# A change to a kernel

A Trainium2 kernel in raw Bass. Each change is traced through the code before it is run; then its result is given, and at the end why.

## The inputs

From the reference program:

~~~python
kernel_name = 'mk_flamingo_gated_d2_seqx_r8_328ff1'
~~~

The reference program's inputs, by name, type and shape:

~~~text
x: float32 [1, 1024, 128]
ctx_1024: float32 [1, 6404, 128]
mask_Bx1xSxS2_bf1: bool [1, 1, 1024, 6404]
g_xattn: float32 [2]
g_ffn: float32 [2]
L0_xattn_Wq: float32 [128, 128]
L0_xattn_bq: float32 [128]
L0_xattn_Wk: float32 [128, 128]
L0_xattn_bk: float32 [128]
L0_xattn_Wv: float32 [128, 128]
L0_xattn_bv: float32 [128]
L0_xattn_Wo: float32 [128, 128]
L0_xattn_bo: float32 [128]
L0_ffn_gamma: float32 [128]
L0_ffn_beta: float32 [128]
L0_ffn_Wg: float32 [8, 128]
L0_ffn_W1: float32 [8, 128, 512]
L0_ffn_b1: float32 [8, 512]
L0_ffn_W2: float32 [8, 512, 128]
L0_ffn_b2: float32 [8, 128]
L1_xattn_Wv: float32 [128, 128]
L1_xattn_bv: float32 [128]
L1_xattn_Wk: float32 [128, 128]
L1_xattn_bk: float32 [128]
L1_xattn_Wq: float32 [128, 128]
L1_xattn_bq: float32 [128]
L1_xattn_Wo: float32 [128, 128]
L1_xattn_bo: float32 [128]
L1_ffn_W1: float32 [8, 128, 512]
L1_ffn_b1: float32 [8, 512]
L1_ffn_W2: float32 [8, 256, 128]
L1_ffn_b2: float32 [8, 128]
L1_ffn_Wr: float32 [128, 8]
L1_ffn_br: float32 [8]
~~~

## The kernel

This version passes the check below. Parts that the changes do not touch are left out, as marked.

~~~python
from contextlib import ExitStack
import concourse.bass as bass
import numpy as np
from concourse import mybir
F32 = mybir.dt.float32
BF16 = mybir.dt.bfloat16
F8 = mybir.dt.float8e5
U8 = mybir.dt.uint8
U16 = mybir.dt.uint16
I32 = mybir.dt.int32
ALU = mybir.AluOpType
ACT = mybir.ActivationFunctionType
AX = mybir.AxisListType
P = 128
C = 128
H = 16
HD = C // H
TQ = 1024
TK = 6404
QT = TQ // P
NFULL = TK // P
TAIL = TK - NFULL * P
NT = NFULL + 1
HALF = 512
E = 8
# ... lines 26 to 29 left out
PARTS = 3
KR = PARTS * HD
QKR = PARTS * KR
MROW = 96
ROWS_MAX = MROW
ROWS_EXP = MROW + PARTS
VW = HD + 1
QG = 4
QGW = TQ // QG
RING = 3
STEP = 2
NSTEP = -(-NT // STEP)
PSLOTS = 5
EXB = 3
# ... lines 44 to 50 stand in the diff
STEPS_OF_3 = (5, 10, 15)
MXU = NT + 3
def mx_steps(ahead):
    steps, t = [], AHEAD
    for s in range(NSTEP - len(ENDING)):
        n = 3 if s in STEPS_OF_3 else 2
        steps.append([("max", t + i) for i in range(n)] + ["out"] * (s == STEP_OUT))
        t += n
    assert t == NT
    return steps + [[u for u in step if ahead or isinstance(u, str)] for step in ENDING]
P_FIVES = NT - 4 * (-NT % 5)
def p_slot(t):
    return t % 5 if t < P_FIVES else (t - P_FIVES) % 4
def p_before(t):
# ... lines 65 to 71 stand in the diff
    with ExitStack() as ctx:
        def sb(name, shape, dt=F32):
            return ctx.enter_context(nc.sbuf_tensor(name, shape, dt))
        sems = {}
        def sem(name):
            if name not in sems:
                sems[name] = ctx.enter_context(nc.semaphore(name))
            return sems[name]
# ... lines 80 to 82 left out
        ps = ctx.enter_context(nc.psum_tensor("ps", [P, 8, HALF], F32))
        def flat3(t):
            return t[:, :, :].rearrange("p a b -> p (a b)")
        ctx_t = sb("ctx_t", [P, TK])
        w1_1 = ctx_t[:, 0:E * FF].rearrange("p (e f) -> p e f", e=E)
        w2_1 = ctx_t[:, E * FF:E * FF + E * 2 * C].rearrange("p (e t d) -> p e t d", e=E, t=2)
        k_ring = sb("k_ring", [P, RING * TK], BF16)
        q_ring = sb("q_ring", [P, RING * TQ], BF16)
        gate_bc = k_ring[:, 0:E * TQ * 2].bitcast(F32).rearrange("p (e q) -> p e q", e=E)
        v_all = sb("v_all", [P, NT, H, VW])
# ... lines 93 to 100 stand in the diff
        w1_0 = big[:, 0:E * FF].rearrange("p (e f) -> p e f", e=E)
        w2_0 = big[:, E * FF:2 * E * FF].rearrange("p (e t d) -> p e t d", e=E, t=4)
        mask_n = big[:, :].bitcast(F8).rearrange("p (t q) -> p t q", t=NT)
        spare = big[:, 2 * E * FF:]
        k_f = spare[:, 0:2 * HALF].rearrange("p (a w) -> p a w", a=2)
        k_rest = spare[:, 2 * HALF:4 * HALF].rearrange("p (a w) -> p a w", a=2)
        k_st = spare[:, 4 * HALF:7 * HALF].bitcast(BF16).rearrange("p (a b w) -> p a b w", a=2, b=PARTS)
# ... lines 108 to 113 left out
        x_sb = sb("x_sb", [P, QT, C])
        o_all = sb("o_all", [P, QT, (H + 1) * HD])
# ... lines 116 to 120 left out
        w_att = sb("w_att", [P, 2, 4, C])
        b_col = sb("b_col", [P, 2, 2])
        b_row = sb("b_row", [P, 2, 2, C])
# ... lines 124 to 134 left out
        ones_b = sb("ones_b", [P, QGW], BF16)
        rank = sb("rank", [P, E])
        st = sb("st", [P, QT, 6])
        mv = sb("mv", [P, QT, 2])
        var_e = sb("var_e", [P, QT])
        std = sb("std", [P, QT])
# ... lines 141 to 147 stand in the diff
        def mx(slot):
            return ps[:, 2 * slot:2 * slot + 2, :]
        def flat(ap):
# ... lines 151 to 157 stand in the diff
        LAST = LAST2 + MXU - AHEAD
        MX_OUT = sum(len(u) for u in mx_steps(True)[:STEP_OUT + 1])
        def wait_apart(eng, name, s, value, apart=True):
            eng.wait_ge(s, value)
            if apart and not isinstance(value, int):
                eng.sem_inc(sem(f"{name}_apart"), 1)
        block = ctx.enter_context(nc.Block())
# ... lines 165 to 179 stand in the diff
                    sp.dma_start(w_gate[:, l, :], a[f"w_gate{l}"]).then_inc(sem("small_in"), 16)
                    sp.dma_start(b1_col[:, l, :], a[f"b1_{l}"]).then_inc(sem("small_in"), 16)
                    sp.dma_start(b2_sb[:, l, :], a[f"b2_{l}"]).then_inc(sem("small_in"), 16)
                for n, w in enumerate(("gamma", "beta")):
                    sp.dma_start(gb_row[:, n, :], a[w].partition_broadcast(P)).then_inc(sem("small_in"), 16)
                sp.dma_start(br_row[:, :], a["br"].partition_broadcast(P)).then_inc(sem("small_in"), 16)
# ... lines 186 to 188 left out
            def store_k(l):
                for c in range(NCH):
                    sp.wait_ge(sem(f"k_split{l}"), c + 1)
                    sp.dma_start(k_parts[l][:, :, HALF * c:HALF * c + chunk_w[c]],
                                 k_st[:, c % 2, :, 0:chunk_w[c]]).then_inc(sem(f"k_stored{l}_{c % 2}"), 16)
            def store_q(l):
                for half in range(2):
                    sp.wait_ge(sem(f"q_split{l}"), half + 1)
                    for b in range(PARTS):
                        for d in range(PARTS):
                            sp.dma_start(q_rows[l].rearrange("h b d a w -> b a h d w")[b, d][:, :, HALF * half:HALF * half + HALF],
# ... lines 200 to 212 stand in the diff
                with sp.If(sp.value_load(flag[0:1, 0:1], min_val=0, max_val=1) > 0):
# ... lines 214 to 224 stand in the diff
                def place(w):
                    return h % RING * w if isinstance(h, int) else sp.snap((h % RING) * w)
                koff, qoff = place(TK), place(TQ)
                if not isinstance(h, int):
                    wait_apart(sp, "sp", sem(f"scored{l}"), h * (2 * NT) - (RING - 1) * 2 * NT)
                for b in range(PARTS):
                    sp.dma_start(k_ring[b * KR:(b + 1) * KR, bass.ds(koff, TK)],
                                 k_parts[l][bass.ds(h * HD, HD)].rearrange("d a w -> (d a) w")
                                 ).then_inc(sem(f"head_in{l}"), 16)
# ... lines 234 to 246 stand in the diff
            def spread_gates(l):
                sp.wait_ge(sem(f"gate_t{l}"), 1)
                sp.dma_start(gate_rows[l], gate_t[:, :]).then_inc(sem(f"gate_out{l}"), 16)
                sp.wait_ge(sem(f"gate_out{l}"), 16)
# ... lines 251 to 261 stand in the diff
            sp.wait_ge(sem("k_proj1"), NCH)
            sp.dma_start(w1_1, a["w1_1"].rearrange("e d f -> d e f")).then_inc(sem("experts_in1"), 16)
            sp.dma_start(w2_1.rearrange("p e t d -> p (e t) d"),
# ... lines 265 to 271 left out
            sp.dma_start(out.rearrange("(t p) c -> p t c", p=P), x_sb[:, :, :]).then_inc(sem("out_stored"), 16)
            sp.wait_ge(sem("out_stored"), 16)
        @block.gpsimd
        def _(pool):
            chain = [0]
            def link(ins):
                chain[0] += 1
                ins.then_inc(sem("pool_chain"), 1)
                pool.wait_ge(sem("pool_chain"), chain[0])
            def constants():
                link(nc.gpsimd.memset(ident_f[:, :], 0.0))
                nc.gpsimd.affine_select(out=ident_f[:, :], in_=ident_f[:, :], compare_op=ALU.not_equal, fill=1.0,
# ... lines 284 to 310 stand in the diff
                    for n, (_, t1) in enumerate(V_CHUNKS):
# ... lines 312 to 338 stand in the diff
            def turned(tag, bank, dst):
                act.wait_ge(sem(f"turned_{tag}"), 2)
                A(dst, flat(ps[:, bank:bank + 2, :]), ACT.Identity).then_inc(sem(f"copied_{tag}"), 1)
            def project_q(l):
                turned(f"q{l}", 4, x_t)
                act.wait_ge(sem(f"k_split{l}"), NCH)
                act.wait_ge(sem(f"k_stored{l}_0"), 16 * (-(-NCH // 2)))
                act.wait_ge(sem(f"k_stored{l}_1"), 16 * (NCH // 2))
                for half in range(2):
# ... lines 348 to 362 stand in the diff
                A(o_raw[:, :], ps[:, 7, 0:QGW], ACT.Identity).then_inc(sem(f"o_raw{l}"), 1)
            def exp_head(l, h, out_unit):
                for t in range(NT):
                    k = width(t)
                    act.wait_ge(sem(f"pv_done{l}"), h * NT + (NT + p_before(t) + 1))
                    for half in range(2):
                        u = 2 * t + half
                        act.wait_ge(sem(f"scored{l}"), h * (2 * NT) + (u + 1))
# ... lines 371 to 384 left out
            def gates_turned(l):
                act.wait_ge(sem(f"gate_turned{l}"), 1)
                A(gate_t[:, :], flat(ps[0:E, 2:4, :]), ACT.Identity).then_inc(sem(f"gate_t{l}"), 1)
            def experts0():
                for u in range(E * 2 * 4):
                    e, t = u // 8, u % 4
                    act.wait_ge(sem("hidden0"), u + 1)
                    if u >= 4:
                        act.wait_ge(sem("gated0"), u - 3)
                    A(h_ring[:, u % 4, :], ps[:, u % 4, :], ACT.Gelu_apprx_tanh,
                      bias=b1_col[:, 0, e * 4 + t:e * 4 + t + 1]).then_inc(sem("act_done0"), 1)
            def experts1():
                for u in range(E * 2):
                    e = u // 2
                    act.wait_ge(sem("hidden1"), 4 * u + 2)
                    for t in range(2):
                        if u >= 2:
                            act.wait_ge(sem("gated1"), 2 * (u - 2) + t + 1)
                        A(h_ring[:, 2 * (u % 2) + t, :], ps[:, t, :], ACT.Silu,
                          bias=b1_col[:, 1, e * 4 + t:e * 4 + t + 1]).then_inc(sem("act_done1"), 1)
            def y_out(l):
                act.wait_ge(sem(f"down{l}"), 2 * E * (4, 2)[l])
# ... lines 407 to 420 stand in the diff
            gates(0)
            gates_turned(0)
            experts0()
# ... lines 424 to 435 left out
        def _(dve):
            V = nc.vector
            chain = [0]
            def link(ins):
                chain[0] += 1
                ins.then_inc(sem("dve_chain"), 1)
                dve.wait_ge(sem("dve_chain"), chain[0])
            def note(ins):
                chain[0] += 1
                ins.then_inc(sem("dve_chain"), 1)
            def settle():
                dve.wait_ge(sem("dve_chain"), chain[0])
            def layer_norm(tag, src, dst, done=None):
# ... lines 449 to 454 left out
                V.tensor_scalar(var_e[:, :], mv[:, :, 1], EPS, None, ALU.add).then_inc(sem(f"var_{tag}"), 1)
                dve.wait_ge(sem(f"std_{tag}"), 1)
                link(V.reciprocal(r_std[:, :], std[:, :]))
                for t in range(QT):
                    ins = V.tensor_scalar(dst[:, t, :], src[:, t, :], mv[:, t, 0:1], r_std[:, t:t + 1],
                                          ALU.subtract, ALU.mult)
                    ins.then_inc(sem(done), 1) if done else note(ins)
                settle()
            def split(f, parts, rest, w):
# ... lines 464 to 483 stand in the diff
                    split(q_f[:, half, :], k_st[:, half, :, :], k_rest[:, half, :], HALF).then_inc(sem(f"q_split{l}"), 1)
            def max_tile(l, h, unit, t, slot):
                k = width(t)
                dve.wait_ge(sem(f"mx_filled{l}"), unit + 1)
                if t >= 2:
                    dve.wait_ge(sem(f"mx_done{l}"), unit - 1)
                    V.tensor_tensor(m_run[0:k, t % 2, :], flat(mx(slot)[0:k]), m_run[0:k, t % 2, :], ALU.max
                                    ).then_inc(sem(f"mx_done{l}"), 1)
                else:
                    if not (isinstance(h, int) and h == 0):
                        dve.wait_ge(sem(f"m_joined{l}"), h)
                    V.tensor_copy(m_run[:, t, :], flat(mx(slot))).then_inc(sem(f"mx_done{l}"), 1)
            def join(l, unit):
                dve.wait_ge(sem(f"mx_done{l}"), unit + 1)
                V.tensor_tensor(m_join, m_run[:, 0, :], m_run[:, 1, :], ALU.max).then_inc(sem(f"m_joined{l}"), 1)
            def reduce_max(l, h, unit, slot):
                dve.wait_ge(sem(f"mx_filled{l}"), unit + 1)
                V.tensor_reduce(m_neg[:, 0, :], flat(mx(slot)).rearrange("p (t k) -> p t k", k=P), AX.X, ALU.max,
                                negate=True).then_inc(sem(f"mx_done{l}"), 1)
                dve.wait_ge(sem(f"mx_done{l}"), unit + 1)
                V.tensor_copy(m_pad[:, :, MROW], m_neg[:, 0, :]).then_inc(sem(f"m_split{l}"), 1)
# ... lines 505 to 511 left out
            def set_rows(l, h, unit, slot):
                dve.wait_ge(sem(f"mx_filled{l}"), unit + 1)
                V.tensor_copy(q_ring[MROW:MROW + PARTS, bass.ds((h % RING) * TQ, TQ)],
                              ps[MROW:MROW + PARTS, 2 * slot, :].bitcast(BF16)).then_inc(sem(f"mx_done{l}"), 1)
            def o_norm(l, h, base, slot):
                o = mx(slot)[:, 0, 0:2 * P].rearrange("p (c g d) -> p c g d", c=2, g=QG)
                dve.wait_ge(sem(f"mx_filled{l}"), base + 1)
                V.reciprocal(r_den[:, :].rearrange("p (c g) -> p c g", c=2), o[:, :, :, HD]).then_inc(sem(f"r_den{l}"), 1)
                dve.wait_ge(sem(f"r_den{l}"), h + 1)
                V.tensor_tensor(o_all[:, :, bass.ds(h * HD, HD)].rearrange("p (g c) d -> p c g d", c=2), o[:, :, :, 0:HD],
                                r_den[:, :].rearrange("p (c g o) -> p c g o", c=2, o=1).broadcast_to([P, 2, QG, HD]),
                                ALU.mult).then_inc(sem(f"mx_done{l}"), 1)
            def one_unit(l, h, kind, unit, slot):
                if kind == "out":
                    o_norm(l, h, unit, slot)
                elif kind == "turn":
                    reduce_max(l, h + 1, unit, slot)
                elif kind == "rows":
                    set_rows(l, h + 1, unit, slot)
                else:
                    what, t = kind
                    max_tile(l, h + (1 if what == "max" else 2), unit, t, slot)
# ... lines 534 to 541 stand in the diff
                    base = dve.snap(h * MXU)
                    for j, kind in enumerate(k for step in mx_steps(True) for k in step):
                        one_unit(l, h, kind, base + (FIRST + j), j % 2)
                for j, kind in enumerate(k for step in mx_steps(False) for k in step):
# ... lines 546 to 559 stand in the diff
                dve.wait_ge(sem("g_tanh"), 1)
                dve.wait_ge(sem(f"o_proj{l}"), 2)
                bias = b_row[:, l, 1:2, :].broadcast_to([P, QT, C])
                V.tensor_tensor(x_ln[:, :, :], flat(ps[:, 2:4, :]).rearrange("p (t c) -> p t c", c=C), bias, ALU.add
# ... lines 564 to 567 left out
            def top_two(l):
# ... lines 569 to 574 left out
                dve.wait_ge(sem("rank"), E + 3)
# ... lines 576 to 618 left out
                                    ALU.mult).then_inc(sem("gated0"), 1)
            def gate_experts1():
                for u in range(E * 2):
# ... lines 622 to 625 left out
                    for t in range(2):
# ... lines 627 to 631 left out
                        V.scalar_tensor_tensor(out=hg_ring[:, n % 8, :], in0=ps[:, 2 + t, :],
                                               scalar=b1_col[:, 1, e * 4 + 2 + t:e * 4 + 3 + t], in1=h_ring[:, slot, :],
                                               op0=ALU.add, op1=ALU.mult).then_inc(sem("glu1"), 1)
# ... lines 635 to 637 left out
            def ffn_out(l):
# ... lines 639 to 643 left out
                V.scalar_tensor_tensor(out=flat(x_sb), in0=y, scalar=g_tanh[:, 2 + l:3 + l], in1=flat(x_sb),
                                       op0=ALU.mult, op1=ALU.add).then_inc(sem(f"ffn_done{l}" if l == 0 else "x_final"), 1)
            def turn_mask():
                dve.wait_ge(sem("flag_ready"), 1)
                with dve.If(dve.value_load(flag[0:1, 0:1], min_val=0, max_val=1) > 0):
                    dve.wait_ge(sem("q_stored1"), 16 * 18)
                    V.memset(big[:, NFULL * TQ // 4:], 0.0).then_inc(sem("mask_tail"), 1)
                    for c in range(NFULL // MCH + 1):
                        dve.wait_ge(sem("mask_again"), 16 * (c + 1))
# ... lines 653 to 669 stand in the diff
            link(V.tensor_tensor(x_n[:, :, :], x_n[:, :, :], gb_row[:, 0:1, :].broadcast_to([P, QT, C]), ALU.mult))
# ... lines 671 to 676 stand in the diff
            queries(1)
            turn_mask()
            maxima(1)
            attention_out(1)
            layer_norm("f1", x_sb, x_n, "xn_f1")
            top_two(1)
            gate_experts1()
# ... lines 684 to 710 stand in the diff
                    mm = pe.transpose(ps[:, bank + t // 4, P * (t % 4):P * (t % 4) + P], src(t), ident_f[:, :])
                    if t % 4 == 3:
                        mm.then_inc(sem(f"turned_{tag}"), 1)
            def queries(l):
                turn(f"q{l}", lambda t: x_n[:, t, :], 4, f"xn_q{l}", QT)
# ... lines 716 to 728 left out
            def max_tile(l, unit, slot, koff, qoff, t, masked):
                if not (isinstance(unit, int) and unit < 2):
                    wait_apart(pe, "pe", sem(f"mx_done{l}"), unit - 1, masked or t == NT - 1)
                for half in range(2):
                    mm = score(mx(slot)[:, half, :], koff, qoff, t, half, ROWS_MAX, masked)
                mm.then_inc(sem(f"mx_filled{l}"), 1)
            def turn_max(l, h, unit, slot):
                pe.wait_ge(sem(f"mx_done{l}"), unit - 1)
                pe.wait_ge(sem(f"m_joined{l}"), h + 1)
                for t in range(QT):
                    mm = pe.transpose(mx(slot)[:, t // 4, P * (t % 4):P * (t % 4) + P], m_join[:, P * t:P * t + P], ident_f[:, :])
                mm.then_inc(sem(f"mx_filled{l}"), 1)
            def turn_rows(l, h, unit, slot):
                pe.wait_ge(sem(f"mx_done{l}"), unit - 1)
                pe.wait_ge(sem(f"m_split{l}"), h * 4 + 4)
                rows = ps[:, 2 * slot, :].bitcast(BF16)
                for t in range(QT):
                    mm = pe.transpose(rows[:, P * t:P * t + P], m_pad[:, t, :], ident_b[:, :])
                mm.then_inc(sem(f"mx_filled{l}"), 1)
            def turn_out(l, h, unit, slot):
                pe.wait_ge(sem(f"mx_done{l}"), unit - 1)
                pe.wait_ge(sem(f"o_raw{l}"), h + 1)
                for c in range(2):
                    mm = pe.transpose(mx(slot)[:, 0, P * c:P * c + P], o_raw[:, P * c:P * c + P], ident_f[:, :])
# ... lines 753 to 757 left out
            def weigh(l, h, t):
# ... lines 759 to 761 left out
                for n, (t0, _) in enumerate(V_CHUNKS):
                    if t == t0:
                        pe.wait_ge(sem(f"v_head{l}"), h * len(V_CHUNKS) + (n + 1))
                wait_apart(pe, "pe", sem(f"exp_done{l}"), h * (2 * NT) + (2 * t + 2 + EXB), t == NT - 1)
                for g in range(QG):
                    mm = pe.matmul(ps[32 * g:32 * g + VW, 7, 0:QGW], v_head[0:k, t, :], probs[0:k, p_slot(t), QGW * g:QGW * g + QGW],
                                   start=(t == 0), stop=(t == NT - 1))
                mm.then_inc(sem(f"pv_done{l}"), 1)
            def place(n, w):
                return n % RING * w if isinstance(n, int) else pe.snap((n % RING) * w)
            def one_unit(l, h, kind, unit, slot, at, masked):
                if kind == "out":
                    turn_out(l, h, unit, slot)
                elif kind == "turn":
                    turn_max(l, h + 1, unit, slot)
                elif kind == "rows":
                    turn_rows(l, h + 1, unit, slot)
                else:
# ... lines 780 to 786 stand in the diff
                for s in range(NSTEP):
                    scores = list(range(2 * STEP * s, min(2 * STEP * (s + 1), 2 * NT)))
                    if ("next", 0) in steps[s]:
                        pe.wait_ge(sem(f"head_in{l}"), h * 64 + 192)
                    exp_unit(l, h, *at[0], scores.pop(0), masked)
                    for kind in (steps[s] + [None] * 2)[:2]:
                        if scores:
                            exp_unit(l, h, *at[0], scores.pop(0), masked)
# ... lines 795 to 800 stand in the diff
                        weigh(l, h, t)
                    for kind in steps[s][2:]:
                        one_unit(l, h, kind, base + j, j % 2, at[1:], masked)
                        j += 1
                for t in range(STEP * (NSTEP - 1), NT):
# ... lines 806 to 823 stand in the diff
                                   start=True, stop=True)
                    if t % 4 == 3:
                        mm.then_inc(sem(f"o_proj{l}"), 1)
            def gating(l):
                turn(f"f{l}", lambda t: x_n[:, t, :], 0, f"xn_f{l}", (1, QT)[l])
                pe.wait_ge(sem(f"copied_f{l}"), 1)
                pe.wait_ge(sem("small_in"), SMALL_IN)
                for t in range(QT):
                    mm = pe.matmul(ps[:, 7, E * t:E * t + E], x_t[:, P * t:P * t + P], w_gate[:, l, :], start=True, stop=True)
                mm.then_inc(sem(f"logits{l}"), 1)
            def turn_gates(l):
                pe.wait_ge(sem(f"gates{l}"), 1)
                for t in range(QT):
                    mm = pe.transpose(ps[0:E, 2 + t // 4, P * (t % 4):P * (t % 4) + P], ga[:, 4, t, :], ident_f[:, :])
                mm.then_inc(sem(f"gate_turned{l}"), 1)
            def experts(l):
# ... lines 840 to 858 left out
                def down(u):
                    e, half = u // 2, u % 2
                    for t in range(nd):
                        n = nd * u + t
                        pe.wait_ge(sem(f"gated{l}"), n + 1)
                        mm = pe.matmul(ps[:, 4 + half, :], w2[:, e, t, :], hg_ring[:, n % 8, :],
                                       start=False, stop=(e == E - 1 and t == nd - 1))
                        mm.then_inc(sem(f"down{l}"), 1)
# ... lines 867 to 871 left out
                down(2 * E - 1)
            def y_out(l):
                pe.wait_ge(sem(f"y_t{l}"), 1)
                for t in range(QT):
                    mm = pe.transpose(ps[:, t // 4, P * (t % 4):P * (t % 4) + P], y_t[:, P * t:P * t + P], ident_f[:, :])
# ... lines 877 to 891 stand in the diff
            queries(1)
            pe.wait_ge(sem("flag_ready"), 1)
            with pe.If(pe.value_load(flag[0:1, 0:1], min_val=0, max_val=1) > 0):
                pe.wait_ge(sem("mask_turned"), NFULL // MCH + 1)
# ... lines 896 to 902 left out
def kernel(x, ctx_1024, mask_Bx1xSxS2_bf1, g_xattn, g_ffn, **w):
# ... lines 904 to 915 left out
    for l in range(2):
        for n in "qkvo":
            arrays[f"w{n}{l}"] = lay(np.asarray(w[f"L{l}_xattn_W{n}"]).T)
            bias = np.asarray(w[f"L{l}_xattn_b{n}"])
# ... lines 920 to 930 left out
~~~

## The check

Each version is built for the chip and then run in the instruction-level simulator with its race detector on. The run must end, and the outputs must be finite and agree with the reference within bounds. A version can fail by a data race, a semaphore race, a deadlock, NaN or inf, wrong values, a read of memory that it has not written, or a refusal by the build. The simulator fills memory that was never written with NaN and refuses most reads of bytes that still belong to an earlier tile.

## Change 1, to the kernel above

~~~diff
--- before.py
+++ after.py
@@ -44,7 +44,7 @@
 V_CHUNKS = [(0, 12), (12, 24), (24, 36), (36, NT)]
 AHEAD = 8
 ENDING = [[("next", 0)], ["turn", ("next", 1)], [("next", 2), ("next", 3)], ["rows", ("next", 4), ("next", 5)],
-          [("next", 6), ("next", 7)], []]
+          [("next", 6)], [("next", 7)]]
 ENDING_UNITS = sum(ENDING, [])
 AFTER_ROWS = len(ENDING_UNITS) - 1 - ENDING_UNITS.index("rows")
 STEP_OUT = 1
@@ -65,7 +65,7 @@
     return max(u for u in range(-NT, t) if p_slot(u % NT) == p_slot(t))
 assert MXU % 2 == 0 and AHEAD % 2 == 0 and 2 * NT % EXB == 0
 assert P_FIVES % 5 == 0 and (NT - P_FIVES) % 4 == 0 and all(t - p_before(t) >= 4 for t in range(NT))
-MCH = 10
+MCH = 5
 def width(t):
     return P if t < NFULL else TAIL
 def block_kernel(nc, a, out):
@@ -93,8 +93,8 @@
         v_head = sb("v_head", [P, NT, VW])
         probs = sb("probs", [P, PSLOTS + 1, TQ])
         m_join = probs[:, PSLOTS, :]
-        mask_stage = probs[:, 0:3, :].rearrange("p a b -> p (a b)")[:, 0:MCH * TQ // 4].bitcast(U8)
-        mask_junk = probs[:, 3:6, :].rearrange("p a b -> p (a b)")[:, 0:MCH * TQ // 4].bitcast(BF16)
+        mask_stage = [flat3(probs)[:, n * MCH * TQ // 4:(n + 1) * MCH * TQ // 4].bitcast(U8) for n in range(2)]
+        mask_junk = flat3(probs)[:, 3 * TQ:3 * TQ + MCH * TQ // 4].bitcast(BF16)
         h_ring = probs[:, 0:2, :].rearrange("p a (b c) -> p (a b) c", b=2)
         hg_ring = probs[:, 2:6, :].rearrange("p a (b c) -> p (a b) c", b=2)
         big = sb("big", [P, NT * TQ // 4])
@@ -141,7 +141,7 @@
         r_std = sb("r_std", [P, QT])
         ga = sb("ga", [P, 6, QT, E])
         gs = sb("gs", [P, 6, QT])
-        m_sum = sb("m_sum", [P, 8])
+        m_sum = sb("m_sum", [P, NFULL // MCH + 1])
         m_tot = sb("m_tot", [P, 1])
         flag_f = sb("flag_f", [1, 1])
         flag = sb("flag", [1, 1], I32)
@@ -151,7 +151,8 @@
             return ap.rearrange("p a b -> p (a b)")
         NCH = -(-TK // HALF)
         chunk_w = [min(HALF, TK - HALF * c) for c in range(NCH)]
-        ATT_IN, SMALL_IN = 16 * 16, 16 * 9
+        CTX_CHUNKS = [(0, 2 * HALF), (2 * HALF, 6 * HALF), (6 * HALF, TK)]
+        ATT_IN, SMALL_IN = 8 * 16, 16 * 9
         FIRST = NT + len(ENDING_UNITS)
         LOOP = H - 2
         LAST2 = FIRST + MXU * LOOP
@@ -165,15 +166,17 @@
         @block.sync
         def _(sp):
             def setup():
-                for l in range(2):
+                def attention_weights(l):
                     for n, w in enumerate("qkvo"):
-                        sp.dma_start(w_att[:, l, n, :], a[f"w{w}{l}"]).then_inc(sem("att_w_in"), 16)
+                        sp.dma_start(w_att[:, l, n, :], a[f"w{w}{l}"]).then_inc(sem(f"att_w_in{l}"), 16)
                     for n, w in enumerate("qk"):
-                        sp.dma_start(b_col[:, l, n:n + 1], a[f"b{w}{l}"]).then_inc(sem("att_w_in"), 16)
+                        sp.dma_start(b_col[:, l, n:n + 1], a[f"b{w}{l}"]).then_inc(sem(f"att_w_in{l}"), 16)
                     for n, w in enumerate("vo"):
-                        sp.dma_start(b_row[:, l, n, :], a[f"b{w}{l}"].partition_broadcast(P)).then_inc(sem("att_w_in"), 16)
-                for c0, c1 in ((0, 2048), (2048, TK)):
+                        sp.dma_start(b_row[:, l, n, :], a[f"b{w}{l}"].partition_broadcast(P)).then_inc(sem(f"att_w_in{l}"), 16)
+                attention_weights(0)
+                for c0, c1 in CTX_CHUNKS:
                     sp.dma_start(ctx_t[:, c0:c1], a["ctx_t"][:, c0:c1]).then_inc(sem(f"ctx_in{c0}"), 16)
+                attention_weights(1)
                 sp.dma_start(g_raw[:, 0:2], a["g_xattn"].partition_broadcast(P)).then_inc(sem("g_in"), 16)
                 sp.dma_start(g_raw[:, 2:4], a["g_ffn"].partition_broadcast(P)).then_inc(sem("g_in"), 16)
                 for l in range(2):
@@ -200,13 +203,13 @@
                                          k_st[:, half, b, :]).then_inc(sem(f"q_stored{l}"), 16)
             def check_mask():
                 for c in range(NFULL // MCH):
-                    if c:
-                        sp.wait_ge(sem("mask_summed"), c)
-                    sp.dma_start(mask_stage.rearrange("p (t q) -> p t q", q=TQ),
+                    if c > 1:
+                        sp.wait_ge(sem("mask_summed"), c - 1)
+                    sp.dma_start(mask_stage[c % 2].rearrange("p (t q) -> p t q", q=TQ),
                                  a["mask_t"][c * MCH * P:(c + 1) * MCH * P, :].rearrange("(t p) q -> p t q", p=P)
-                                 ).then_inc(sem("mask_in"), 16)
-                sp.wait_ge(sem("mask_summed"), NFULL // MCH)
-                sp.dma_start(mask_stage[0:TAIL, 0:TQ], a["mask_t"][NFULL * P:TK, :]).then_inc(sem("mask_in"), 16)
+                                 ).then_inc(sem(f"mask_in{c % 2}"), 16)
+                sp.wait_ge(sem("mask_summed"), NFULL // MCH - 1)
+                sp.dma_start(mask_stage[0][0:TAIL, 0:TQ], a["mask_t"][NFULL * P:TK, :]).then_inc(sem("mask_in0"), 16)
             def build_mask():
                 sp.wait_ge(sem("flag_ready"), 1)
                 sp.wait_ge(sem("ffn_done0"), 1)
@@ -214,11 +217,11 @@
                     for c in range(NFULL // MCH):
                         if c:
                             sp.wait_ge(sem("mask_turned"), c)
-                        sp.dma_start(mask_stage.rearrange("p (t q) -> p t q", q=TQ),
+                        sp.dma_start(mask_stage[0].rearrange("p (t q) -> p t q", q=TQ),
                                      a["mask_t"][c * MCH * P:(c + 1) * MCH * P, :].rearrange("(t p) q -> p t q", p=P)
                                      ).then_inc(sem("mask_again"), 16)
                     sp.wait_ge(sem("mask_turned"), NFULL // MCH)
-                    sp.dma_start(mask_stage[0:TAIL, 0:TQ], a["mask_t"][NFULL * P:TK, :]).then_inc(sem("mask_again"), 16)
+                    sp.dma_start(mask_stage[0][0:TAIL, 0:TQ], a["mask_t"][NFULL * P:TK, :]).then_inc(sem("mask_again"), 16)
                 with sp.Else():
                     sp.nop()
             def load_head(l, h):
@@ -234,13 +237,15 @@
                 sp.dma_start(q_ring[0:QKR, bass.ds(qoff, TQ)],
                              q_rows[l][bass.ds(h, 1)].rearrange("h b d a w -> (h b d a) w")).then_inc(sem(f"head_in{l}"), 16)
             def load_heads(l):
-                sp.wait_ge(sem("ring_set"), 2 * (l + 1))
+                sp.wait_ge(sem("ring_set"), 3 + 2 * l)
                 sp.wait_ge(sem(f"k_stored{l}_0"), 16 * (-(-NCH // 2)))
                 sp.wait_ge(sem(f"k_stored{l}_1"), 16 * (NCH // 2))
                 sp.wait_ge(sem(f"q_stored{l}"), 16 * 18)
                 for h in range(RING):
                     load_head(l, h)
                     sp.wait_ge(sem(f"head_in{l}"), 64 * (h + 1))
+                if l == 0:
+                    check_mask()
                 with sp.Fori(RING, H) as h:
                     load_head(l, h)
                     wait_apart(sp, "sp", sem(f"head_in{l}"), 64 * h + 64)
@@ -251,11 +256,10 @@
                 for e in range(E):
                     sp.dma_start(gate_bc[:, e, :], gate_rows[l][e:e + 1, :].rearrange("e q -> (e q)").partition_broadcast(P)
                                  ).then_inc(sem(f"gate_bc{l}_{e}"), 16)
+            sp.dma_start(x_sb[:, :, :], a["x"].rearrange("(t p) c -> p t c", p=P)).then_inc(sem("x_in"), 16)
             setup()
-            sp.dma_start(x_sb[:, :, :], a["x"].rearrange("(t p) c -> p t c", p=P)).then_inc(sem("x_in"), 16)
             store_k(0)
             store_q(0)
-            check_mask()
             load_heads(0)
             store_k(1)
             sp.wait_ge(sem("v_proj1"), NCH)
@@ -284,27 +288,21 @@
                                         base=0, pattern=[[-1, P]], channel_multiplier=1).then_inc(sem("ident"), 1)
                 pool.wait_ge(sem("ident"), 1)
                 nc.gpsimd.tensor_copy(ident_b[:, :], ident_f[:, :]).then_inc(sem("ident"), 1)
-                link(nc.gpsimd.memset(v_all[:, :, :, :], 1.0))
-                nc.gpsimd.memset(ones_b[:, :], 1.0).then_inc(sem("v_ones"), 1)
+                nc.gpsimd.memset(ones_b[:, :], 1.0).then_inc(sem("ones_set"), 1)
                 for e in range(E):
                     nc.gpsimd.memset(rank[:, e:e + 1], float(E - e)).then_inc(sem("rank"), 1)
                 nc.gpsimd.memset(ones_f[:, :], 1.0).then_inc(sem("rank"), 1)
                 nc.gpsimd.memset(m_pad[:, :, :], 0.0).then_inc(sem("rank"), 1)
                 nc.gpsimd.tensor_scalar(neg_i[:, :], ident_f[:, :], MASKED, 0.0, ALU.mult, ALU.add).then_inc(sem("rank"), 1)
                 pool.wait_ge(sem("rank"), E + 3)
-            def set_ring(l):
-                nc.gpsimd.memset(q_ring[2 * 32:MROW, :], 0.0).then_inc(sem("ring_z"), 1)
-                pool.wait_ge(sem("ring_z"), l + 1)
-                nc.gpsimd.memset(k_ring[2 * 32:MROW, :], 0.0).then_inc(sem("ring_set"), 1)
-                pool.wait_ge(sem("ring_set"), 2 * l + 1)
-                nc.gpsimd.memset(k_ring[MROW:P, :], 1.0).then_inc(sem("ring_set"), 1)
-                pool.wait_ge(sem("ring_set"), 2 * l + 2)
             def v_chunk(l, h, n):
                 t0, t1 = V_CHUNKS[n]
                 nc.gpsimd.tensor_copy(v_head[:, t0:t1, :], v_all[:, t0:t1, bass.ds(h, 1), :].rearrange("p t o d -> p t (o d)")
                                       ).then_inc(sem(f"v_head{l}"), 1)
             def v_heads(l):
                 pool.wait_ge(sem(f"v_set{l}"), NCH + 1)
+                if l == 0:
+                    pool.wait_ge(sem("v_init"), 2)
                 for n in range(len(V_CHUNKS)):
                     v_chunk(l, 0, n)
                 with pool.Fori(1, H) as h:
@@ -312,27 +310,29 @@
                         pool.wait_ge(sem(f"pv_done{l}"), h * NT + t1)
                         v_chunk(l, h, n)
             constants()
-            set_ring(0)
             v_heads(0)
             pool.wait_ge(sem("v_head0"), H * len(V_CHUNKS))
-            pool.wait_ge(sem("ffn_done0"), 1)
-            set_ring(1)
             v_heads(1)
         @block.scalar
         def _(act):
             A = nc.scalar.activation
-            def project_k(l):
-                if l:
-                    act.wait_ge(sem("q_split0"), 2)
-                    act.wait_ge(sem("q_stored0"), 16 * 18)
+            def project_k():
                 for c in range(NCH):
                     w = chunk_w[c]
-                    act.wait_ge(sem(f"k_proj{l}"), c + 1)
+                    act.wait_ge(sem("k_proj0"), c + 1)
                     if c >= 2:
-                        act.wait_ge(sem(f"k_split{l}"), c - 1)
-                        act.wait_ge(sem(f"k_stored{l}_{c % 2}"), 16 * (c // 2))
-                    A(k_f[:, c % 2, 0:w], ps[:, c % 2, 0:w], ACT.Identity, bias=b_col[:, l, 1:2]).then_inc(sem(f"k_evac{l}"), 1)
-                    A(k_st[:, c % 2, 0, 0:w], ps[:, c % 2, 0:w], ACT.Identity, bias=b_col[:, l, 1:2]).then_inc(sem(f"k_evac{l}"), 1)
+                        act.wait_ge(sem("k_split0"), c - 1)
+                        act.wait_ge(sem(f"k_stored0_{c % 2}"), 16 * (c // 2))
+                    A(k_f[:, c % 2, 0:w], ps[:, c % 2, 0:w], ACT.Identity, bias=b_col[:, 0, 1:2]).then_inc(sem("k_evac0"), 1)
+                    A(k_st[:, c % 2, 0, 0:w], ps[:, c % 2, 0:w], ACT.Identity, bias=b_col[:, 0, 1:2]).then_inc(sem("k_evac0"), 1)
+            def set_v(c):
+                n = min(4, NFULL - 4 * c)
+                act.wait_ge(sem("v_proj0"), c + 1)
+                bank = ps[:, 4 + c % 4, :].rearrange("p (t h d) -> p t h d", t=4, h=H)
+                A(v_all[:, 4 * c:4 * c + n, :, 0:HD], bank[:, 0:n], ACT.Identity).then_inc(sem("v_set0"), 1)
+                if c == NCH - 1:
+                    act.wait_ge(sem("v_init"), 2)
+                    A(v_all[0:TAIL, NFULL:NT, :, 0:HD], bank[0:TAIL, n:n + 1], ACT.Identity).then_inc(sem("v_set0"), 1)
             def std_of(tag):
                 act.wait_ge(sem(f"var_{tag}"), 1)
                 A(std[:, :], var_e[:, :], ACT.Sqrt).then_inc(sem(f"std_{tag}"), 1)
@@ -348,15 +348,13 @@
                     act.wait_ge(sem(f"q_proj{l}"), half + 1)
                     A(q_f[:, half, :], ps[:, 6 + half, :], ACT.Identity, bias=b_col[:, l, 0:1]).then_inc(sem(f"q_evac{l}"), 1)
                     A(k_st[:, half, 0, :], ps[:, 6 + half, :], ACT.Identity, bias=b_col[:, l, 0:1]).then_inc(sem(f"q_evac{l}"), 1)
-            def sum_mask():
-                for c in range(NFULL // MCH + 1):
-                    act.wait_ge(sem("mask_in"), 16 * (c + 1))
-                    rows, n = (P, MCH * TQ // 2) if c < NFULL // MCH else (TAIL, TQ // 2)
-                    if c:
-                        act.wait_ge(sem("mask_summed"), c)
-                    A(mask_junk[0:rows, 0:n], mask_stage[0:rows, 0:2 * n].bitcast(U16), ACT.Copy,
-                      accum_out=m_sum[0:rows, c:c + 1]).then_inc(sem("mask_summed"), 1)
-                act.wait_ge(sem("mask_summed"), NFULL // MCH + 1)
+            def sum_mask(c):
+                act.wait_ge(sem(f"mask_in{c % 2}"), 16 * (c // 2 + 1))
+                rows, n = (P, MCH * TQ // 2) if c < NFULL // MCH else (TAIL, TQ // 2)
+                if c:
+                    act.wait_ge(sem("mask_summed"), c)
+                A(mask_junk[0:rows, 0:n], mask_stage[c % 2][0:rows, 0:2 * n].bitcast(U16), ACT.Copy,
+                  accum_out=m_sum[0:rows, c:c + 1]).then_inc(sem("mask_summed"), 1)
             def evacuate(l, h, out_unit):
                 act.wait_ge(sem(f"pv_done{l}"), h * NT + NT)
                 act.wait_ge(sem(f"mx_filled{l}"), out_unit)
@@ -407,14 +405,17 @@
                 A(y_t, flat(ps[:, 4:6, :]), ACT.Identity).then_inc(sem(f"y_t{l}"), 1)
             act.wait_ge(sem("g_in"), 32)
             A(g_tanh[:, :], g_raw[:, :], ACT.Tanh).then_inc(sem("g_tanh"), 1)
-            act.wait_ge(sem("att_w_in"), ATT_IN)
+            act.wait_ge(sem("att_w_in0"), ATT_IN)
             std_of("q0")
-            project_k(0)
+            project_k()
             project_q(0)
-            sum_mask()
+            for c in range(NCH):
+                set_v(c)
+                if c < NFULL // MCH + 1:
+                    sum_mask(c)
+            act.wait_ge(sem("mask_summed"), NFULL // MCH + 1)
             exp_all(0)
             turned("o0", 0, x_t)
-            project_k(1)
             std_of("f0")
             std_of("g0")
             turned("f0", 0, x_t)
@@ -464,20 +465,37 @@
                 link(V.tensor_tensor(rest[:, 0:w], f[:, 0:w], parts[:, 0, 0:w], ALU.subtract))
                 link(V.tensor_copy(parts[:, 1, 0:w], rest[:, 0:w]))
                 return V.tensor_tensor(parts[:, 2, 0:w], rest[:, 0:w], parts[:, 1, 0:w], ALU.subtract)
-            def keys_values(l):
-                dve.wait_ge(sem("v_ones"), 1)
+            def split_keys():
                 for c in range(NCH):
-                    dve.wait_ge(sem(f"k_evac{l}"), 2 * (c + 1))
-                    split(k_f[:, c % 2, :], k_st[:, c % 2, :, :], k_rest[:, c % 2, :], chunk_w[c]).then_inc(sem(f"k_split{l}"), 1)
-                    dve.wait_ge(sem(f"v_proj{l}"), c + 1)
+                    dve.wait_ge(sem("k_evac0"), 2 * (c + 1))
+                    split(k_f[:, c % 2, :], k_st[:, c % 2, :, :], k_rest[:, c % 2, :], chunk_w[c]).then_inc(sem("k_split0"), 1)
+            def next_keys_values():
+                dve.wait_ge(sem("v_head0"), H * len(V_CHUNKS))
+                dve.wait_ge(sem("q_stored0"), 16 * 18)
+                dve.wait_ge(sem("att_w_in1"), ATT_IN)
+                for c in range(NCH):
+                    w = chunk_w[c]
+                    dve.wait_ge(sem("k_proj1"), c + 1)
+                    if c >= 2:
+                        dve.wait_ge(sem(f"k_stored1_{c % 2}"), 16 * (c // 2))
+                    for dst in (k_f[:, c % 2, 0:w], k_st[:, c % 2, 0, 0:w]):
+                        ins = V.tensor_scalar(dst, ps[:, c % 2, 0:w], b_col[:, 1, 1:2], None, ALU.add)
+                        ins.then_inc(sem("k_evac1"), 1)
+                    dve.wait_ge(sem("k_evac1"), 2 * (c + 1))
+                    split(k_f[:, c % 2, :], k_st[:, c % 2, :, :], k_rest[:, c % 2, :], w).then_inc(sem("k_split1"), 1)
                     n = min(4, NFULL - 4 * c)
-                    def add_bias(rows, t0, n, b0):
-                        src = ps[0:rows, 2 + c % 2, b0 * P:(b0 + n) * P].rearrange("p (t h d) -> p t h d", t=n, h=H)
-                        bias = b_row[0:rows, l, 0, :].rearrange("p (t h d) -> p t h d", t=1, h=H).broadcast_to([rows, n, H, HD])
-                        return V.tensor_tensor(v_all[0:rows, t0:t0 + n, :, 0:HD], src, bias, ALU.add)
-                    add_bias(P, 4 * c, n, 0).then_inc(sem(f"v_set{l}"), 1)
+                    dve.wait_ge(sem("v_proj1"), c + 1)
+                    bank = ps[:, 2 + c % 2, :].rearrange("p (t h d) -> p t h d", t=4, h=H)
+                    V.tensor_copy(v_all[:, 4 * c:4 * c + n, :, 0:HD], bank[:, 0:n]).then_inc(sem("v_set1"), 1)
                     if c == NCH - 1:
-                        add_bias(TAIL, NFULL, 1, n).then_inc(sem(f"v_set{l}"), 1)
+                        V.tensor_copy(v_all[0:TAIL, NFULL:NT, :, 0:HD], bank[0:TAIL, n:n + 1]).then_inc(sem("v_set1"), 1)
+            def set_ring(l):
+                if l == 0:
+                    V.memset(q_ring[2 * 32:MROW, :], 0.0).then_inc(sem("ring_set"), 1)
+                else:
+                    dve.wait_ge(sem("gated0"), 2 * E * 4)
+                V.memset(k_ring[2 * 32:MROW, :], 0.0).then_inc(sem("ring_set"), 1)
+                V.memset(k_ring[MROW:P, :], 1.0).then_inc(sem("ring_set"), 1)
             def queries(l):
                 for half in range(2):
                     dve.wait_ge(sem(f"q_evac{l}"), 2 * (half + 1))
@@ -534,8 +552,7 @@
                     if t == NT - 1:
                         join(l, unit)
             def maxima(l):
-                if l == 0:
-                    dve.wait_ge(sem("mask_summed"), NFULL // MCH + 1)
+                dve.wait_ge(sem("rank"), E + 3)
                 for unit, kind in enumerate([("max", t) for t in range(NT)] + ENDING_UNITS):
                     one_unit(l, -1, kind, unit, (unit + FIRST) % 2)
                 with dve.Fori(0, LOOP) as h:
@@ -546,14 +563,20 @@
                     one_unit(l, H - 2, kind, LAST2 + j, j % 2)
                 o_norm(l, H - 1, LAST, 0)
                 dve.wait_ge(sem(f"mx_done{l}"), LAST + 1)
+                if l == 0:
+                    next_keys_values()
                 o_norm(l, H, LAST + 1, 1)
+                dve.wait_ge(sem(f"mx_done{l}"), LAST + 2)
+                V.tensor_tensor(o_all[:, :, HD:HD + C], o_all[:, :, HD:HD + C], b_row[:, l, 0:1, :].broadcast_to([P, QT, C]),
+                                ALU.add).then_inc(sem(f"o_biased{l}"), 1)
             def attention_out(l):
                 if l == 0:
                     dve.wait_ge(sem("mask_summed"), NFULL // MCH + 1)
-                    link(V.tensor_scalar(m_sum[:, 0:5], m_sum[:, 0:5], -257.0 * MCH * TQ / 2, None, ALU.add))
-                    link(V.tensor_scalar(m_sum[0:TAIL, 5:6], m_sum[0:TAIL, 5:6], -257.0 * TQ / 2, None, ALU.add))
-                    link(V.tensor_reduce(m_tot[:, :], m_sum[:, 0:5], AX.X, ALU.add))
-                    V.tensor_tensor(m_tot[0:TAIL, :], m_tot[0:TAIL, :], m_sum[0:TAIL, 5:6], ALU.add).then_inc(sem("mask_tot"), 1)
+                    n = NFULL // MCH
+                    link(V.tensor_scalar(m_sum[:, 0:n], m_sum[:, 0:n], -257.0 * MCH * TQ / 2, None, ALU.add))
+                    link(V.tensor_scalar(m_sum[0:TAIL, n:n + 1], m_sum[0:TAIL, n:n + 1], -257.0 * TQ / 2, None, ALU.add))
+                    link(V.tensor_reduce(m_tot[:, :], m_sum[:, 0:n], AX.X, ALU.add))
+                    V.tensor_tensor(m_tot[0:TAIL, :], m_tot[0:TAIL, :], m_sum[0:TAIL, n:n + 1], ALU.add).then_inc(sem("mask_tot"), 1)
                     dve.wait_ge(sem("mask_all"), 1)
                     link(V.tensor_scalar(flag_f[:, :], ps[0:1, 7, 0:1], -0.5, None, ALU.is_lt))
                     V.tensor_copy(flag[:, :], flag_f[:, :]).then_inc(sem("flag_ready"), 1)
@@ -653,17 +676,19 @@
                         rows, n = (P, MCH) if c < NFULL // MCH else (TAIL, 1)
                         dve.wait_ge(sem("mask_tail"), 1)
                         V.tensor_scalar(mask_n[0:rows, c * MCH:c * MCH + n, :],
-                                        mask_stage[0:rows, 0:n * TQ].rearrange("p (t q) -> p t q", t=n), -1.0, 1.0,
+                                        mask_stage[0][0:rows, 0:n * TQ].rearrange("p (t q) -> p t q", t=n), -1.0, 1.0,
                                         ALU.mult, ALU.add, saturate=False).then_inc(sem("mask_turned"), 1)
                 with dve.Else():
                     dve.nop()
+            V.memset(v_all[:, :, :, HD:VW], 1.0).then_inc(sem("v_init"), 1)
+            V.memset(v_all[:, NFULL:NT, :, 0:HD], 0.0).then_inc(sem("v_init"), 1)
+            set_ring(0)
             dve.wait_ge(sem("x_in"), 16)
             layer_norm("q0", x_sb, x_n, "xn_q0")
-            keys_values(0)
+            split_keys()
             queries(0)
             maxima(0)
             attention_out(0)
-            keys_values(1)
             dve.wait_ge(sem("small_in"), SMALL_IN)
             layer_norm("f0", x_sb, x_ln)
             layer_norm("g0", x_ln, x_n)
@@ -671,6 +696,7 @@
             V.tensor_tensor(x_n[:, :, :], x_n[:, :, :], gb_row[:, 1:2, :].broadcast_to([P, QT, C]), ALU.add).then_inc(sem("xn_f0"), 1)
             top_two(0)
             gate_experts0()
+            set_ring(1)
             ffn_out(0)
             dve.wait_ge(sem("ffn_done0"), 1)
             layer_norm("q1", x_sb, x_n, "xn_q1")
@@ -684,27 +710,23 @@
             ffn_out(1)
         @block.tensor
         def _(pe):
-            def keys_values(l):
-                pe.wait_ge(sem("att_w_in"), ATT_IN)
-                pe.wait_ge(sem("ctx_in0"), 16)
-                for c in range(NCH):
-                    if c == 3:
-                        pe.wait_ge(sem("ctx_in2048"), 16)
-                    if c >= 2:
-                        pe.wait_ge(sem(f"k_evac{l}"), 2 * (c - 1))
-                    w = chunk_w[c]
-                    pe.matmul(ps[:, c % 2, 0:w], w_att[:, l, 1, :], ctx_t[:, HALF * c:HALF * c + w],
-                              start=True, stop=True).then_inc(sem(f"k_proj{l}"), 1)
-                    if c == 0 and l:
-                        pe.wait_ge(sem("att_added0"), 1)
-                    if c >= 2:
-                        pe.wait_ge(sem(f"v_set{l}"), c - 1)
-                    for j in range(4):
-                        t = 4 * c + j
-                        if t < NT:
-                            mm = pe.matmul(ps[0:width(t), 2 + c % 2, P * j:P * j + P], ctx_t[:, P * t:P * t + width(t)],
-                                           w_att[:, l, 2, :], start=True, stop=True)
-                    mm.then_inc(sem(f"v_proj{l}"), 1)
+            def keys(l, c):
+                w = chunk_w[c]
+                if l == 0:
+                    for c0, _ in CTX_CHUNKS:
+                        if c * HALF == c0:
+                            pe.wait_ge(sem(f"ctx_in{c0}"), 16)
+                if c >= 2:
+                    pe.wait_ge(sem(f"k_evac{l}"), 2 * (c - 1))
+                pe.matmul(ps[:, c % 2, 0:w], w_att[:, l, 1, :], ctx_t[:, HALF * c:HALF * c + w],
+                          start=True, stop=True).then_inc(sem(f"k_proj{l}"), 1)
+            def values(l, c, bank, banks):
+                if c >= banks:
+                    pe.wait_ge(sem(f"v_set{l}"), c - banks + 1)
+                for t in range(4 * c, min(4 * c + 4, NT)):
+                    mm = pe.matmul(ps[0:width(t), bank + c % banks, P * (t % 4):P * (t % 4) + P],
+                                   ctx_t[:, P * t:P * t + width(t)], w_att[:, l, 2, :], start=True, stop=True)
+                mm.then_inc(sem(f"v_proj{l}"), 1)
             def turn(tag, src, bank, after, n):
                 pe.wait_ge(sem(after), n)
                 for t in range(QT):
@@ -780,7 +802,7 @@
                     what, t = kind
                     koff, qoff = at[0 if what == "max" else 1]
                     max_tile(l, unit, slot, koff, qoff, t, masked)
-            def head(l, h, base, masked, steps):
+            def head(l, h, base, masked, steps, keys_values=False):
                 at = [(place(h + n, TK), place(h + n, TQ)) for n in range(3)]
                 wait_apart(pe, "pe", sem(f"mx_done{l}"), base - AFTER_ROWS if not isinstance(h, int) or h < H - 1 else base, masked)
                 j = 0
@@ -795,6 +817,13 @@
                         if kind:
                             one_unit(l, h, kind, base + j, j % 2, at[1:], masked)
                             j += 1
+                    if keys_values and (s == 1 or s and s % 2 == 0):
+                        c = s // 2
+                        if c == 0:
+                            pe.wait_ge(sem("att_w_in1"), ATT_IN)
+                            pe.wait_ge(sem("mx_done0"), LAST + 1)
+                        keys(1, c)
+                        values(1, c, 2, 2)
                     for u in scores:
                         exp_unit(l, h, *at[0], u, masked)
                     for t in range(STEP * (s - 1), STEP * s) if s else ():
@@ -806,18 +835,24 @@
                     weigh(l, h, t)
             def attention(l, masked):
                 pe.wait_ge(sem(f"head_in{l}"), 64)
-                pe.matmul(ps[:, 7, 0:QGW], ones_b[:, 0:P], ones_b[:, 0:QGW], start=True, stop=True).then_inc(sem(f"pv_done{l}"), NT)
                 for unit, kind in enumerate([("max", t) for t in range(NT)] + ENDING_UNITS):
                     if kind == ("next", 0):
                         pe.wait_ge(sem(f"head_in{l}"), 128)
                     one_unit(l, -1, kind, unit, (unit + FIRST) % 2, [(0, 0), (TK, TQ)], masked)
+                    if l == 0 and unit % 4 == 3 and unit // 4 < NCH:
+                        values(0, unit // 4, 4, 4)
+                if l == 0:
+                    pe.wait_ge(sem("v_set0"), NCH + 1)
+                pe.matmul(ps[:, 7, 0:QGW], ones_b[:, 0:P], ones_b[:, 0:QGW], start=True, stop=True).then_inc(sem(f"pv_done{l}"), NT)
                 with pe.Fori(0, LOOP) as h:
                     head(l, h, pe.snap(h * MXU + FIRST), masked, mx_steps(True))
                 head(l, H - 2, LAST2, masked, mx_steps(False))
-                head(l, H - 1, LAST, masked, [["out"] if s == 1 else [] for s in range(NSTEP)])
+                head(l, H - 1, LAST, masked, [["out"] if s == 1 else [] for s in range(NSTEP)], l == 0)
+                if l == 0:
+                    pe.wait_ge(sem("v_set1"), NCH + 1)
                 turn_out(l, H, LAST + 1, 1)
             def attention_out(l):
-                turn(f"o{l}", lambda t: o_all[:, t, HD:HD + C], 0, f"mx_done{l}", LAST + 2)
+                turn(f"o{l}", lambda t: o_all[:, t, HD:HD + C], 0, f"o_biased{l}", 1)
                 pe.wait_ge(sem(f"copied_o{l}"), 1)
                 for t in range(QT):
                     mm = pe.matmul(ps[:, 2 + t // 4, P * (t % 4):P * (t % 4) + P], x_t[:, P * t:P * t + P], w_att[:, l, 3, :],
@@ -877,15 +912,16 @@
                     if t % 4 == 3:
                         mm.then_inc(sem(f"turned_y{l}"), 1)
             pe.wait_ge(sem("ident"), 2)
-            pe.wait_ge(sem("v_ones"), 1)
-            keys_values(0)
+            pe.wait_ge(sem("ones_set"), 1)
+            pe.wait_ge(sem("att_w_in0"), ATT_IN)
+            for c in range(NCH):
+                keys(0, c)
             queries(0)
             attention(0, False)
             pe.wait_ge(sem("mask_tot"), 1)
             pe.wait_ge(sem("rank"), E + 3)
             pe.matmul(ps[0:1, 7, 0:1], m_tot[:, :], ones_f[:, :], start=True, stop=True).then_inc(sem("mask_all"), 1)
             attention_out(0)
-            keys_values(1)
             gating(0)
             experts(0)
             y_out(0)
~~~

### Trace

**Step 1. The hunks in order.**
- `ENDING` splits its last pair: `[("next", 6)], [("next", 7)]`; the unit count stays 10.
- `MCH` 10 to 5; `mask_stage` becomes two buffers in `probs`, `mask_junk` still starts at `3 * TQ`; `m_sum` widens to `NFULL // MCH + 1`.
- `CTX_CHUNKS`, `ATT_IN = 8 * 16`; weights load per layer on `att_w_in0/1`.
- `check_mask` moves into `load_heads(0)` after the first three heads, on `mask_in0/1`.
- `load_heads` waits `ring_set` at `3 + 2 * l`; `set_ring` goes from pool to DVE; `v_all` ones and tail zeros go to DVE (`v_init`).
- ACT: `project_k` serves layer 0 only; `set_v` evacuates V from banks 4-7; `sum_mask(c)` interleaves.
- DVE: `split_keys`, `next_keys_values`, the V bias moved to `o_biased`.
- PE: `keys`, `values`, layer-1 projections inside the last head of layer 0, and the bank-7 zero-fill matmul delayed.

**Step 2. Sizes.** TK = 6404, so NFULL = 50, TAIL = 4, NT = 51, NCH = 13, NSTEP = 26. `NFULL // MCH` = 10, and `m_sum` has 11 columns. One stage holds 5·1024/4 = 1280 floats, two end at 2560, below 3·1024 = 3072. Junk spans 3072 to 4352, inside slots 3 and 4, below `m_join` at 5120. The old junk spanned slots 3 to 5, so `m_join` is now free during the mask sum; this explains the removed DVE wait on `mask_summed`. The bf16 junk has 2560 elements, equal to n = 5·1024/2.

**Step 3. Mask DMA protocol.** For c = 0 and 1 nothing is awaited; c = 2 waits `mask_summed` ≥ 1, which is sum 0, the reader of stage 0. c = 9 waits 8, covering sum 7 on stage 1. The tail uses stage 0 after 9, covering sum 8. ACT waits `mask_in{c%2}` ≥ 16·(c//2+1): c = 10 waits 96 on `mask_in0`, fed by c = 0, 2, 4, 6, 8 and the tail, six increments. Two DMAs on one semaphore are never in flight together, since c+2 follows sum c. Do other users of `probs` overlap? `m_join` is slot 5 only, and `exp_all(0)` follows the `mask_summed` ≥ 11 wait on ACT. That closes.

**Step 4. Ordering of check_mask against progress.** SP reaches it after three head loads. ACT runs `set_v(0)` then `sum_mask(0)`. `set_v(c)` needs `v_proj0` ≥ c+1, issued by PE at unit 4c+3 of the first maxima. For c = 12, unit 51 is `("next", 0)`'s neighbour: units 0-50 are max, 51 is ("next",0), so values(0,12) comes at unit 51. PE needs `head_in0` ≥ 128, which SP supplies before `check_mask`. PE's `values` c ≥ 4 waits `v_set0` ≥ c-3, given by `set_v(c-4)`, preceded on ACT by `sum_mask(c-5)`, which needs only SP and ACT. No cycle. SP's loop for heads 3 on waits `scored`, which comes later than the mask load. No deadlock here.

**Step 5. Banks 4-7 in layer 0.** Which other work uses them? `max_tile` uses `mx(slot)` with slots 0 and 1, banks 0-3. Scores in `exp_unit` are on unseen banks, EXB = 3, presumably 4-6; they start after `v_set0` ≥ 14 on PE, since PE waits before its bank-7 matmul and before any `head`. `turned("q0", 4, x_t)` reads banks 4-5 and `q_proj` uses 6-7. PE's first `values(0, 0, 4, 4)` at unit 3 writes bank 4. PE has waited `head_in0` ≥ 64, which SP issues only after `q_stored0`, after `q_split0`, after `q_evac0`, after ACT reads of banks 4-7. That orders it.

**Step 6. V rows in `set_v`.** c = 11: n = min(4, 6) = 4, tiles 44-47. c = 12: n = 2, tiles 48, 49, then tile 50 from `bank[0:TAIL, 2:3]`. PE writes tile 50 as `ps[0:4, ...]`, with `width(50)` = 4. `v_set0` totals 14 = NCH+1, matching both waits. ACT waits `v_init` ≥ 2 before the tail write, which overlaps the zero memset. The ones column `HD:VW` and columns 0:HD of other tiles are disjoint bytes. The pool waits `v_init` and `v_set0`. The completion counter for `v_init`: both increments come from DVE, the wait is at the full 2. V without its bias, added later to o, is exact because probabilities normalise to one.

**Step 7. `o_biased` and shapes.** `o_all[:, :, HD:HD+C]` plus `b_row[:, l, 0:1, :]` broadcast to [P, QT, C]. `o_norm` at h = -1 writes columns before HD, as the offset implies; head h's output is written at unit h+1. `dve.wait_ge(mx_done, LAST + 2)` orders the last o_norm before the add. The earlier writes were in order with waits on `mx_done`. PE's `turn("o0")` waits `o_biased0` ≥ 1. For the masked layer normalisation still holds, since the bias commutes.

**Step 8. `next_keys_values` and the last head of layer 0.** PE in head 15: steps s = 1, 2, 4, ..., 24 give c = 0, 1, 2, ..., 12; 13 chunks. `keys(1, c)` writes bank c%2 (0/1), `values` banks 2/3. The "out" unit at s = 1 is `one_unit(..., base + 0, 0)`, slot 0, bank 0, done before the insert in the same step; PE then waits `mx_done0` ≥ LAST+1, i.e. DVE's `o_norm(15)`. Slot 1's prior reader is unit LAST-1, also covered. DVE, after LAST+1, enters `next_keys_values` and waits `v_head0` ≥ 64 and `q_stored0`. `v_head0` of head 15: chunk n waits `pv_done0` ≥ 15·51 + t1, i.e. weigh of head 14, complete when head 15's initial weighs finish; no dependence on DVE. PE's c = 2 at s = 4 waits `k_evac1` ≥ 2, from DVE. DVE waits there on PE's earlier chunks, SP's `q_stored0`, `att_w_in1` and `k_stored1`, and the pool. SP: is it in `store_k(1)` by then? It follows `load_heads(0)`, whose last load, h = 15, waits for `scored0` of heads earlier than 13 and then its own DMA. Fine.

**Step 9. Hazards of the layer-1 keys on spare.** `k_f`, `k_st` sit in `big`; k_st was read by `q_stored0` DMAs and awaited. For c ≥ 2 `k_f` is rewritten: the previous `split` ends with an unlinked `tensor_tensor` carrying `k_split1`; it reads `rest` and `parts[1]` and writes `parts[2]`. Next chunk c+1 uses the other halves. At c+2, DVE writes `k_f[c%2]` and `parts[0]`, read by the linked first subtract. `k_rest[c%2]` and `parts[1]`, read by the last op, are rewritten only after `k_stored1_{c%2}`, which follows `k_split1` ≥ c+1. Ordered.

DVE reading PSUM banks: `k_evac1` increments on both reads; PE's bank reuse waits 2(c-1), covering chunk c-2. The V copies read bank 2 + c%2 and PE waits `v_set1` ≥ c-1. `k_ring` is not written here.

**Step 10. `v_all` overwritten at layer 1.** The pool's last read is `v_head0` 64, awaited. `w_att[:, 1]` is awaited by PE through `att_w_in1`; DVE awaits it too for `b_col`. The layer-1 V output is written to columns 0:HD only; tail rows beyond 4 stay zero.

`ctx_t` becomes w1_1 through SP's `k_proj1` ≥ 13 and `v_proj1` ≥ 13 waits. Both are printed in that order.

**Step 11. turn_out(0, 16, LAST+1, 1).** It writes banks 2-3, preceded by PE's `v_set1` ≥ 14, all DVE reads. It also waits `o_raw0`. DVE's `o_norm(l, H, LAST+1, 1)` follows. `turn("o0")` writes banks 0-1: `k_evac1` reads are earlier on DVE than `v_set1`'s last increment, and `o_biased0` follows the `k_split1` chain. ACT's `turned("o0", 0)` reads after. Closed.

**Step 12. set_ring.** DVE emits ring memsets q rows 64-95, k rows 64-95, k rows 96-127. Are 64:96 and QKR consistent? KR = 24, PARTS·KR = 72; loads overwrite rows 64-71 after `ring_set` ≥ 3. `set_rows` writes q rows 96-98, disjoint. Layer 1: the wait `gated0` ≥ 64 covers all readers of `gate_bc` on DVE; two more increments make 5 = 3 + 2·1. q rows 72-95 stay zero from layer 0, since head loads write only 0:72.

But is `gate_bc` in `k_ring` of layer 1's attention in conflict? SP writes `gate_bc` in layer 0 during the FFN, before `gated0`. `set_ring(0)` at DVE start precedes everything. In layer 1, loads follow 5. Does `spread_gates(0)` order after PE's ring reads? It waits `gate_t0`, far after attention.

**Step 13. `rank` and `m_pad`.** The pool's constants no longer gate through `ring_set`; DVE waits `rank` ≥ 11 in `maxima`, before `m_pad` writes and before `mx_done` work. PE's `turn_rows` follows `m_split`, set after that wait. `neg_i` is used only in masked scores. Pool gate removed: `ffn_done0` wait; `v_heads(1)` now waits `v_set1` ≥ 14. The pool writes `v_head` for layer 1 head 0 while PE may still be running head 15 of layer 0, whose `weigh` reads `v_head`.

**Step 14. Follow that.** Pool: `pool.wait_ge(sem("v_head0"), 64)`, then `v_heads(1)`: waits `v_set1` ≥ 14, then `v_chunk(1, 0, n)` overwrites `v_head` tiles 0-11, ..., 36-50. DVE's last `v_set1` comes after `v_proj1` ≥ 13, issued by PE at s = 24 of head 15. In step 24, after the insert, `weigh` runs for t in `range(2·23, 48)` = 46, 47, then s = 25 gives 48, 49, and the closing loop gives t = 50. These five read `v_head[:, 46:51]` after `v_proj1` fired. The pool's chunk 3 (36-50) waits on nothing of layer 0's `pv_done0` for head 15: in `v_heads(l)` the first four chunks have no `pv_done` wait. Before the change `ffn_done0` gave that order; now `v_set1` = 14 implies only PE up to s = 24's values. PE's `weigh(0, 15, 46..50)` and the pool write of tiles 36-50 are unordered. Even chunk 0-2's reads finish only by PE order: weigh up to t = 45 was issued before `values(1, 12)`, and matmuls complete in order, but tiles 46-50 are open.

Does another line restore it? DVE's `o_norm(H)` comes after `next_keys_values`, so it does not precede `v_set1`. The `v_head0` wait concerns pool copies only. No printed wait closes it.

**Step 15. Remaining places.** The `ENDING` shift: `AFTER_ROWS` counts units after "rows", unchanged at 4. `mx_steps` lists keep 26 entries. `flat3(probs)` and `V.memset` operands are legal SBUF accesses; the `u8` to `u16` bitcasts match the old form.

**Step 16. Weighing.** Everything else traced closes by a named wait. One access is unordered: pool `v_chunk(1, 0, 3)` against PE's last five `weigh` of layer 0. It is missing on every schedule, so a race detector should report it; values might also be wrong, but the race is met first. Forecast: a data race on `v_head`.

Verdict before the run: it fails with a data race (chance of passing: 10 in 100).

### Result

The version failed with a data race.

~~~text
RaceCondition: Single-core race (core 0)
WRITE(v_head) without proper synchronization with prior op READ(v_head) which is PE instruction #6937, but this WRITE is only synchronized with PE instructions through #6932.
Prior Instruction I-8616 :  PE Matmult out=[dt.float32@ps_set+396800:[[4096, 9], [1, 256]]] in=[dt.float32@probs_set+3840:[[6144, 128], [1, 256]], dt.float32@v_head_set+414:[[459, 128], [1, 9]]] start_tensor_calc=False stop_tensor_calc=False tile_size=(128, 32) tile_position=(0, 96)  update:S[pv_done0]++1
Current Instruction I-501 :  PL TensorCopy out=[dt.float32@v_head_set+324:[[459, 128], [1, 135]]] in=[dt.float32@v_all_set+5184:[[7344, 128], [144, 15], [1, 9]]]  update:S[v_head1]++1
~~~

## Trying a fix

Step 14 found it: PE #6937 is `weigh` of tile 46 (offset 414 = 46·9), PL I-501 is `v_chunk(1, 0, 3)` (324 = 36·9, 135 = 15·9). Pool needs a wait for `pv_done0` ≥ (H + 1)·NT = 867, the count after head 15.

~~~diff
--- before.py
+++ after.py
@@ -313,4 +313,5 @@
             v_heads(0)
             pool.wait_ge(sem("v_head0"), H * len(V_CHUNKS))
+            pool.wait_ge(sem("pv_done0"), (H + 1) * NT)
             v_heads(1)
         @block.scalar
~~~

The opening matmul adds 51 to `pv_done0` and 16 heads add 816, so 867 is reached only with the last `weigh` of layer 0; every `v_head` read then precedes `v_heads(1)`. PE's last weighs need no layer-1 copy from the pool, so no cycle arises, and no increment follows the counted ones. The main risk is a second race hidden behind this one, in the layer-1 projections or the moved `set_ring`; their printed waits appear complete. Chance of passing: 84 in 100.

The patched version passed the check.

The run confirms the wait at 867, in the simulator only, as the patched version was not run on a chip. It cures the fault: every layer-0 `weigh` is complete before the pool refills `v_head`. It gives up a small overlap, since chunks 0 to 2 hold tiles 0 to 35, already read, yet now wait for tile 50 as well. No other printed place needed mending.

## Why change 1 failed

Before the change, `pool.wait_ge(sem("ffn_done0"), 1)` held the pool's layer-1 copies behind the last `weigh` of layer 0. The `v_set1` wait did so too, because PE began the layer-1 projections only after `attention_out(0)`. The change removed the first wait and moved the projections into head 15, so `v_set1` can now reach 14 before tiles 46 to 50 are read. The rule, from the message and the Trainium skill's page "Trainium Architecture — The Big Picture": engines are ordered only by semaphores, and unsynchronised access to the same memory is a real hazard. A chip could mix layer-1 values into layer 0's last tiles; not run.

The trace in hindsight. The verdict was right. Step 14 decided it, and its reasoning holds: no `pv_done` wait in the first four chunks, and tiles 46 to 50 read after `v_proj1`.

Step 7 is false at "`o_norm` at h = -1 writes columns before HD": the prologue has no "out" unit, and the call with h = 0 writes columns 0:8.

Step 8 is false at "complete when head 15's initial weighs finish": head 14's own closing loop issues its last reads, before head 15 starts.

Three smaller slips change nothing in the verdict. Step 1 calls the opening bank-7 matmul a zero-fill, but both its operands are slices of `ones_b`, so it writes 128. Step 10 gives the two SP waits in the wrong order: `v_proj1` is printed before `k_proj1`. Step 11 says that `turn_out` writes banks 2-3, but `mx(slot)[:, 0, ...]` with slot 1 is bank 2 alone.

Step 5 guessed the banks of `exp_unit`, whose lines are not printed. The patched version's pass supports the trace's conclusions on deadlock and banks in the simulator only.

To carry over. When work is moved earlier and a late wait such as `ffn_done0` is removed, list every buffer it guarded, and check that a remaining wait is ordered after the last reader's completion, by counting it or through a chain of waits. A count of the writer's own copies, or an increment that can fire before those reads, does not give that order.
